# A change to a kernel

A Trainium2 kernel in raw Bass for eight cores. Each change is traced through the code before it is run; then its result is given, and at the end why.

## The inputs

From the reference program:

~~~python
kernel_name = 'mk_prb_d1_jaxref_1024_0112c8'
def setup_inputs(seed: int = 0):
    np.random.seed(seed)
    _w = jnp.asarray
    def _L0_attn_setup():
        import jax, jax.numpy as jnp
        import numpy as np
        B, T = (4, 2048)
        D_MODEL = 1024
        N_HEADS = 8
        HEAD_DIM = 256
        KV_LRANK = 64
        def _orthogonalize_per_head(w):
            chunks = w.reshape(N_HEADS, HEAD_DIM, D_MODEL)
            def ns(m):
                A = m @ m.T
                Bm = 1.5 * jnp.eye(HEAD_DIM, dtype=m.dtype) - 0.5 * A
                return Bm @ m
            return jax.vmap(ns)(chunks).reshape(w.shape)
        key = jax.random.key(seed)
        ks = jax.random.split(key, 6)
        def lin(k, out_dim, in_dim):
            bound = 1.0 / np.sqrt(in_dim)
            return jax.random.uniform(k, (out_dim, in_dim), jnp.float32, -bound, bound)
        Wq = _orthogonalize_per_head(lin(ks[0], N_HEADS * HEAD_DIM, D_MODEL))
        return {'x': jax.random.normal(ks[1], (B, T, D_MODEL), jnp.float32), 'Wq': Wq, 'Wkv_down': lin(ks[2], KV_LRANK, D_MODEL), 'Wk_up': lin(ks[3], N_HEADS * HEAD_DIM, KV_LRANK), 'Wv_up': lin(ks[4], N_HEADS * HEAD_DIM, KV_LRANK), 'Wo': lin(ks[5], D_MODEL, N_HEADS * HEAD_DIM)}
    _L0_attn_in = _L0_attn_setup()
    def _L0_ffn_setup():
        import jax, jax.numpy as jnp
        import numpy as np
        BLOCK = 16
        _GRID = jnp.array([0.0, 0.5, 1.0, 1.5, 2.0, 3.0, 4.0, 6.0], dtype=jnp.float32)
        _MID = jnp.array([0.25, 0.75, 1.25, 1.75, 2.5, 3.5, 5.0], dtype=jnp.float32)
        def fp4_quant_dequant(x):
            shape = x.shape
            xb = x.reshape(shape[:-1] + (shape[-1] // BLOCK, BLOCK))
            scale = jnp.max(jnp.abs(xb), axis=-1, keepdims=True) / 6.0
            scale = jnp.maximum(scale, jnp.float32(1e-12))
            xn = xb / scale
            idx = jnp.searchsorted(_MID, jnp.abs(xn))
            q = _GRID[idx] * jnp.sign(xn) * scale
            return q.reshape(shape)
        def fp4_linear(x, w):
            xq = fp4_quant_dequant(x)
            wq = fp4_quant_dequant(w)
            return jnp.einsum('bsk,nk->bsn', xq, wq)
        key = jax.random.key(seed)
        k1, k2, k3, k4 = jax.random.split(key, 4)
        H, I = (1024, 2816)
        x = jax.random.normal(k1, (4, 4096, H), dtype=jnp.float32)
        w_gate = jax.random.normal(k2, (I, H), dtype=jnp.float32) * 0.02
        w_up = jax.random.normal(k3, (I, H), dtype=jnp.float32) * 0.02
        w_down = jax.random.normal(k4, (H, I), dtype=jnp.float32) * 0.02
        return {'x': x, 'w_gate': w_gate, 'w_up': w_up, 'w_down': w_down}
    _L0_ffn_in = _L0_ffn_setup()
    _d = {
        "L0_attn_x": _L0_attn_in["x"],
        "L0_attn_Wq": _L0_attn_in["Wq"],
        "L0_attn_Wkv_down": _L0_attn_in["Wkv_down"],
        "L0_attn_Wk_up": _L0_attn_in["Wk_up"],
        "L0_attn_Wv_up": _L0_attn_in["Wv_up"],
        "L0_attn_Wo": _L0_attn_in["Wo"],
        "L0_ffn_w_gate": _L0_ffn_in["w_gate"],
        "L0_ffn_w_up": _L0_ffn_in["w_up"],
        "L0_ffn_w_down": _L0_ffn_in["w_down"],
    }
    _x0 = _d["L0_attn_x"]
    _d["L0_attn_x"] = jax.random.normal(jax.random.fold_in(jax.random.key(seed), 1), (4, 4096, 1024), dtype=_x0.dtype)
    del _x0
    return _d
~~~

## The kernel

This version passes the check below. Parts that the changes do not touch are left out, as marked.

~~~python
import numpy as np
import contextlib
import concourse.bass as bass
import concourse.mybir as mybir
from concourse.bass_utils import run_bass_kernel_spmd
F32 = mybir.dt.float32
BF16 = mybir.dt.bfloat16
AF = mybir.ActivationFunctionType
ALU = mybir.AluOpType
AX = mybir.AxisListType
D = 1024
TC = 2048
TB = 4096
NH, HD = 8, 256
DQ = NH * HD
LR = 64
IF = 2816
KC = D // 128
SCALE = 1.0 / 16.0
BOUND2 = (SCALE * 1.02) ** 2
GRID = 2.0 ** 19
SIX = 6.0 * GRID
KADD = 12.5 * 2.0 ** 38
SHRINK = 1.0 - 2.0 ** -22
HCH = [(0, 512), (512, 512), (1024, 512), (1536, 512), (2048, 512), (2560, 256)]
HGR = [(0, 1024), (1024, 1024), (2048, 768)]
ORD = [0, 2, 1, 3, 4, 5, 6, 7, 8, 9, 10, 11, 12, 13, 14, 15]
VO_AT = {4: 0, 5: 1, 6: 2, 7: 3}
LOADS = [("x", 0), ("x", 1), ("x", 2), ("x", 3), ("w", 0), ("w", 1), ("x", 4), ("x", 5), ("w", 2), ("w", 3),
         ("x", 6), ("x", 7), ("w", 4), ("w", 5), ("w", 6), ("w", 7)] + [("x", p) for p in range(8, 16)]
LOAD_OF = {v: m for m, v in enumerate(LOADS)}
JOBS = """T0 T1 K0 T2 T3 K1 W0 Q00 Q01 T4 T5 K2 Q02 W1 Q10 Q11 Q12 T6 T7 K3 Q03 Q13 W2 Q20 Q21 Q22 T8 Q23 W3 T9
          Q30 T10 K4 Q31 T11 Q32 T12 K5 Q33 T13 T14 K6 K7 T15 K8""".split()
KCH = [(512 * c, 512) for c in range(7)] + [(3584, 256), (3840, 256)]
KBANK = [6, 7, 6, 7, 6, 7, 6, 7, 7]
KLAST = [0, 1, 2, 3, 4, 5, 6, 8]
QGROUPS = [["Q00"], ["Q01"], ["Q02", "Q10"], ["Q11"], ["Q12", "Q03"], ["Q13", "Q20"], ["Q21"], ["Q22"],
           ["Q23", "Q30"], ["Q31"], ["Q32"], ["Q33"]]
QGROUP_OF = {q: g for g, qs in enumerate(QGROUPS) for q in qs}
UNITS = [("x", t, 0, D) for t in ORD[:2]]
KA = len(UNITS)
UNITS += [("g", i, 0, D) for i in range(22)] + [("u", i, 0, D) for i in range(22)]
K_GU = len(UNITS)
K_D = K_GU
UNITS += [("d", i, c0, cl) for i in range(8) for c0, cl in HGR]
KF = len(UNITS)
for _i in range(16):
    if _i >= 1 and _i + 1 < 16:
        UNITS.append(("x", ORD[_i + 1], 0, D))
    UNITS += [("h", _i, c0, cl) for c0, cl in HGR]
NU = len(UNITS)
UNIT_OF = {u[:3]: k for k, u in enumerate(UNITS)}
EARLY = UNIT_OF[("h", 1, 0)]
EVENTS = [(it, c) for it in range(16) for c in range(32)]
NE = len(EVENTS)
def mains_before(job):
    return sum({"K": 1, "Q": 1, "W": 2}.get(b[0], 0) for b in JOBS[:JOBS.index(job)])
def norms_before(job):
    return sum(1 for b in JOBS[:JOBS.index(job)] if b[0] in "KQ")
def norms_of(job):
    return norms_before(job) + 1
def att_units(it):
    n = KF - KA
    return range(KA + n * it // 16, KA + n * (it + 1) // 16)
def loads_before(k):
    return sum(1 for m in range(k % 3, k, 3) if m >= KA and UNITS[m][0] != "h")
def tokens_upto(k):
    return sum(1 for m in range(k + 1) if UNITS[m][0] == "x")
def at_once(k):
    return k == NU - 1 or (UNITS[k][:1] == ("h",) and UNITS[k][2] == HGR[2][0] and UNITS[k + 1][0] == "h")
class Count:
    def __init__(self):
        self.n = 0
    def up(self):
        self.n += 1
        return self.n
def build_program():
    nc = bass.Bass("TRN2", target_bir_lowering=False, dynamic_dma_scratch_size=8192)
    x_tok = nc.dram_tensor("x_tok", [16, 128, 2, D], F32, kind="ExternalInput").ap()
    Wq = nc.dram_tensor("Wq", [8, 128, 2, D], F32, kind="ExternalInput").ap()
    WkvT2 = nc.dram_tensor("WkvT2", [128, KC * 2 * LR], F32, kind="ExternalInput").ap()
    Wku = nc.dram_tensor("Wku", [128, 16 * LR], F32, kind="ExternalInput").ap()
    Wvu = nc.dram_tensor("Wvu", [128, 16 * LR], F32, kind="ExternalInput").ap()
    WoT = nc.dram_tensor("WoT", [4, 128, 4, D], F32, kind="ExternalInput").ap()
    Wg = nc.dram_tensor("Wg", [IF, D], F32, kind="ExternalInput").ap()
    Wu = nc.dram_tensor("Wu", [IF, D], F32, kind="ExternalInput").ap()
    Wd = nc.dram_tensor("Wd", [D, IF], F32, kind="ExternalInput").ap()
    constD = nc.dram_tensor("constD", [128, 168], F32, kind="ExternalInput").ap()
    o_out = nc.dram_tensor("o_out", [TC, D], F32, kind="ExternalOutput").ap()
    xq_scr = nc.dram_tensor("xq_scr", [TC, D], BF16, kind="Internal").ap()
    sums_scr = nc.dram_tensor("sums_scr", [16, 1024], F32, kind="Internal").ap()
    rcp_scr = nc.dram_tensor("rcp_scr", [16, 1024], F32, kind="Internal").ap()
    es = contextlib.ExitStack()
    def sem(name):
        return es.enter_context(nc.semaphore(name))
    def sems(name, n):
        return [sem(f"{name}{i}") for i in range(n)]
    def at(name, shape, dt, off):
        return nc.alloc_sbuf_tensor_at(name, shape, dt, offset=off)
    R0 = 8448
    WgT = at("WgT", [128, KC, IF], BF16, R0)
# ... lines 102 to 124 left out
    P = [at(f"P{i}", [128, D], BF16, R4 + 18432 + 2048 * i) for i in range(4)]
    xnb = [at(f"xnb{i}", [128, D], BF16, R4 + 18432 + 2048 * i) for i in range(4)]
    xo = [at(f"xo{i}", [128, D], F32, R4 + 18432 + 4096 * i) for i in range(2)]
    sraw = at("sraw", [128, 512], F32, R4 + 26624)
    hqo = wqo + [at("hqo2", [128, D], BF16, R4 + 28672)]
    st = [at(f"st{i}", [128, 2, 2, 6], F32, R4 + 26624 + 96 * i) for i in range(2)]
    mv = at("mv", [128, 32, 2], F32, R4 + 26816)
    sd = at("sd", [128, 32], F32, R4 + 27072)
    km = at("km", [128, 8], F32, R4 + 27200)
    qm = at("qm", [128, 12], F32, R4 + 27424)
    kmx = at("kmx", [128, 1], F32, R4 + 27264)
    qmx = at("qmx", [128, 1], F32, R4 + 27296)
    b2 = at("b2", [128, 1], F32, R4 + 27328)
    bs = at("bs", [128, 1], F32, R4 + 27360)
    diag = at("diag", [128, 8], F32, R4 + 27392)
    rbc = at("rbc", [128, 512], F32, R4 + 28672)
    sq = [at(f"sq{i}", [128, 512], BF16, R4 + 28672 + 1024 * i) for i in range(2)]
    xqT = [at(f"xqT{i}", [128, KC, 128], BF16, R4 + (30720, 26624)[i]) for i in range(2)]
    const = at("const", [128, 168], F32, R4 + 30720)
    ident = at("ident", [128, 128], BF16, R4 + 31392)
    sel = at("sel", [128, 32], BF16, R4 + 31648)
    selk = at("selk", [128, 128], BF16, R4 + 31712)
    ones = at("ones", [128, 128], F32, R4 + 31968)
    R5 = R4 + 32768
    powr = at("powr", [128, 4], F32, R5)
    negB = at("negB", [128, 4], F32, R5 + 32)
    rstd = at("rstd", [128, 32], F32, R5 + 64)
    nmr = at("nmr", [128, 32], F32, R5 + 192)
    bm2 = at("bm2", [128, 64, 2], F32, R5 + 320)
    bmgs = [at(f"bmg{i}", [128, 64], F32, (R5 + 832, R5 + 1088, R5 + 1536)[i]) for i in range(3)]
    rcp = at("rcp", [128, 64], F32, R2 + 16384)
    rs = at("rs", [128, 2, 8], F32, R5 + 1344)
    rrs = at("rrs", [128, 2, 8], F32, R5 + 1408)
    ps = es.enter_context(nc.psum_tensor("ps", [128, 8, 512], F32))
    psT = ps.bitcast(BF16)
    d_const, d_wkv, d_wku, d_wvu = [sem(n) for n in ("d_const", "d_wkv", "d_wku", "d_wvu")]
    d_x = sems("d_x", 7)
    d_xl, d_sl = sem("d_xl"), sem("d_sl")
    d_latn = sems("d_latn", 8)
    s_cast, s_wcast, s_qmax, s_kmax = [sem(n) for n in ("cast", "wcast", "qmax", "kmax")]
    d_woj = sems("d_woj", 4)
    d_win = sems("d_win", 3)
    d_qo = sems("d_qo", 2)
    d_ho = sems("d_ho", 3)
    d_sum, d_rs, d_rcp, d_rbc = [sem(n) for n in ("d_sum", "d_rs", "d_rcp", "d_rbc")]
    d_xqT = sems("d_xqT", 2)
    d_xo = sems("d_xo", 2)
    d_st = sems("d_st", 2)
    s_prep, s_con, s_mv, s_sd, s_nm, s_rs, s_apply, s_tr, s_trev = [
        sem(n) for n in ("prep", "con", "mv", "sd", "nm", "rs", "apply", "tr", "trev")]
    s_main, s_mainev, s_wab, s_wabev, s_sq, s_nrm = [
        sem(n) for n in ("main", "mainev", "wab", "wabev", "sq", "nrm")]
    s_b2, s_bs, s_diag, s_bb, s_negb = [sem(n) for n in ("b2", "bs", "diag", "bb", "negb")]
    s_sco, s_exp, s_av, s_sev, s_rec, s_ctx, s_vo, s_voev = [
        sem(n) for n in ("sco", "exp", "av", "sev", "rec", "ctx", "vo", "voev")]
    s_dv, s_w, s_mp, s_ma, s_q, s_f, s_xn = [sem(n) for n in ("dv", "w", "mp", "ma", "q", "f", "xn")]
    s_gu, s_sil, s_h, s_dn, s_out = [sem(n) for n in ("gu", "sil", "h", "dn", "out")]
    def tokens(t):
        return x_tok[t // 2, :, t % 2, :]
    def pair_landed(p):
        m = LOAD_OF[("x", p)]
        return d_x[m % 7], 16 * (m // 7 + 1)
    def unit_rows(k):
        kind, i, c0, cl = UNITS[k]
        if kind == "x":
            return tokens(i)
        return {"g": Wg, "u": Wu, "d": Wd}[kind][i * 128:(i + 1) * 128, c0:c0 + cl]
    def out_of(k):
        if k < KF:
            return wqo[k % 2], d_qo[k % 2], 16 * (k // 2)
        return hqo[(k - KF) % 3], d_ho[(k - KF) % 3], 16 * ((k - KF) // 3)
    def bmg(k):
        return bmgs[k % 3]
    N_MAIN = 9 + 16 + 8
    with nc.Block() as blk:
        @blk.sync
        def _(e):
            def load_part(m):
                kind, i = LOADS[m]
                if m >= 7:
                    before, b = LOADS[m - 7]
                    if before == "w":
                        e.wait_ge(s_cast, b + 1)
                    else:
                        e.wait_ge(s_apply, 2 * b + 2)
                        if b < KA:
                            e.wait_ge(s_xn, b + 1)
                if kind == "w":
                    e.dma_start(out=xr[m % 7][:, :, :], in_=Wq[i]).then_inc(d_x[m % 7], 16)
                elif i < 15:
                    e.dma_start(out=xr[m % 7][:, :, :], in_=x_tok[i]).then_inc(d_x[m % 7], 16)
                else:
                    e.dma_start(out=xr[m % 7][:, 0, :], in_=tokens(30)).then_inc(d_x[m % 7], 16)
                    e.dma_start(out=xr[m % 7][:, 1, :], in_=tokens(31)).then_inc(d_xl, 16)
            def load(k):
                if k > 2:
                    e.wait_ge(s_q, k - 2)
                e.dma_start(out=win[k % 3][:, 0:UNITS[k][3]], in_=unit_rows(k)).then_inc(d_win[k % 3], 16)
            def put(k):
                kind, i, c0, cl = UNITS[k]
                e.wait_ge(s_f, k + 1)
                buf, done, _ = out_of(k)
                if kind == "x":
                    e.dma_start(out=xq_scr[i * 128:(i + 1) * 128, :], in_=buf[:, :]).then_inc(done, 16)
                    return
                if kind == "g":
                    dst = WgT[:, :, i * 128:(i + 1) * 128]
                elif kind == "u":
                    dst = WuT[:, :, i * 128:(i + 1) * 128]
                elif kind == "d":
                    dst = WdT[:, c0 // 128:(c0 + cl) // 128, i * 128:(i + 1) * 128]
                else:
                    dst = hqT[i % 2][:, c0 // 128:(c0 + cl) // 128, :]
                e.dma_start(out=dst, in_=buf[:, 0:cl], transpose=True).then_inc(done, 16)
            def lat_transpose(c):
                e.wait_ge(s_mainev, mains_before(f"K{KLAST[c]}") + 1)
                e.dma_start(out=latN[:, c * 512:(c + 1) * 512].rearrange("p (k m) -> p k m", m=128)[:, :, 64:128],
                            in_=latT2[0:64, c * 512:(c + 1) * 512], transpose=True).then_inc(d_latn[c], 16)
            def load_xqT(i):
                t = ORD[i]
                _, done, before = out_of(UNIT_OF[("x", t, 0)])
                e.wait_ge(done, before + 16)
                e.dma_start(out=xqT[i % 2][:, :, :], in_=xq_scr[t * 128:(t + 1) * 128, :], transpose=True).then_inc(d_xqT[i % 2], 16)
            e.dma_start(out=const[:], in_=constD).then_inc(d_const, 16)
            for m in range(len(LOADS)):
# ... lines 250 to 258 left out
            e.wait_ge(s_wcast, 2)
            load(KA)
            put(1)
            load(KA + 1)
            load(KA + 2)
            for c in range(2, 8):
                lat_transpose(c)
            for k in range(KA, KF):
                if k == KA:
                    e.wait_ge(s_main, N_MAIN)
                if k == K_D:
# ... lines 270 to 278 left out
            for k in range(KF, NU):
                kind, i, c0, _ = UNITS[k]
                if kind == "h" and c0 == 0 and i >= 2:
                    e.wait_ge(s_dn, i - 1)
                if kind == "h" and c0 == 0 and k + 3 < NU and UNITS[k + 3][0] == "x":
                    load(k + 3)
                put(k)
# ... lines 286 to 292 left out
        def _(e):
# ... lines 294 to 296 left out
            e.memset(selk[:], 0.5).then_inc(s_prep, 1)
            e.memset(bm2[:, :, 1], 6e-12).then_inc(s_prep, 1)
            e.memset(latN[:].rearrange("p (k m) -> p k m", m=128)[:, :, 0:64], 1.0).then_inc(s_prep, 1)
            def rescale(k):
                F = UNITS[k][3]
                NB = F // 16
                dst, done, before = out_of(k)
                e.wait_ge(s_q, k + 1)
                if before:
                    e.wait_ge(done, before)
                e.tensor_tensor(out=dst[:, 0:F].rearrange("p (b w) -> p b w", w=16),
                                in0=Mb[k % 2][:, 0:F].rearrange("p (b w) -> p b w", w=16),
                                in1=bmg(k)[:, 0:NB].unsqueeze(2).broadcast_to([128, NB, 16]),
                                op=ALU.mult).then_inc(s_f, 1)
            def normal(k, src):
                c = UNITS[k][1]
                e.tensor_scalar(out=win[k % 3][:, :], in0=src, scalar1=nmr[:, c:c + 1], scalar2=rstd[:, c:c + 1],
                                op0=ALU.add, op1=ALU.mult).then_inc(s_xn, 1)
            e.wait_ge(s_prep, 6)
            def inverse_deviation(n, c0, cl):
                c = slice(c0, c0 + cl)
                e.wait_ge(s_mv, n + 1)
                e.tensor_scalar(out=sd[:, c], in0=mv[:, c, 1], scalar1=1e-5, scalar2=1.0, op0=ALU.add,
                                op1=ALU.mult).then_inc(s_sd, 1)
                e.tensor_scalar(out=nmr[:, c], in0=mv[:, c, 0], scalar1=-1.0, scalar2=1.0, op0=ALU.mult,
                                op1=ALU.mult).then_inc(s_nm, 1)
                e.wait_ge(s_sd, n + 1)
                e.tensor_tensor(out=rstd[:, c], in0=sd[:, c], in1=powr[:, 0:cl], op=ALU.pow).then_inc(s_rs, 1)
                e.wait_ge(s_nm, n + 1)
                e.wait_ge(s_rs, n + 1)
            def apply(t):
                if t >= 4:
                    e.wait_ge(s_tr, t - 3)
                e.tensor_scalar(out=xnb[t % 4][:, :], in0=xr[LOAD_OF[("x", t // 2)] % 7][:, t % 2, :],
                                scalar1=nmr[:, t:t + 1], scalar2=rstd[:, t:t + 1], op0=ALU.add,
                                op1=ALU.mult).then_inc(s_apply, 1)
            for p in range(15):
                inverse_deviation(p, 2 * p, 2)
                apply(2 * p)
                apply(2 * p + 1)
                if p < KA:
                    if p == 1:
                        e.wait_ge(s_wcast, 1)
                    normal(p, xr[LOAD_OF[("x", p)] % 7][:, 0, :])
            for t in (30, 31):
                inverse_deviation(t - 15, t, 1)
                apply(t)
            e.wait_ge(s_b2, 1)
            e.tensor_tensor(out=bs[:, :], in0=b2[:, :], in1=powr[:, 2:3], op=ALU.pow).then_inc(s_bs, 1)
            def load_wo(n):
                j, h = n // 2, 2 * (n % 2)
                e.dma_start(out=WoB[:, 4 * j + h:4 * j + h + 2, :], in_=WoT[j, :, h:h + 2, :]).then_inc(d_woj[j], 16)
            def sums_out(it):
                e.wait_ge(s_sev, it + 1)
                for a in range(2):
                    e.dma_start(out=sums_scr[it:it + 1, a * 512:(a + 1) * 512],
                                in_=sraw[64 * a:64 * a + 1, :]).then_inc(d_sum, 16)
            def sums_spread(it):
                e.wait_ge(d_sum, 32 * (it + 1))
                e.dma_start(out=rs[:, it % 2, :],
                            in_=sums_scr[it:it + 1, :].rearrange("o (p f) -> (o p) f", p=128)).then_inc(d_rs, 16)
            def inverse_out(it):
                e.wait_ge(s_rec, it + 1)
                e.dma_start(out=rcp_scr[it:it + 1, :].rearrange("o (p f) -> (o p) f", p=128),
                            in_=rrs[:, it % 2, :]).then_inc(d_rcp, 16)
            def inverse_spread(it):
                e.wait_ge(d_rcp, 16 * (it + 1))
                if it >= 1:
                    e.wait_ge(s_ctx, it)
                e.dma_start(out=rbc[0:64, :], in_=rcp_scr[it:it + 1, 0:512].broadcast_to([64, 512])).then_inc(d_rbc, 16)
                e.dma_start(out=rbc[64:128, :], in_=rcp_scr[it:it + 1, 512:1024].broadcast_to([64, 512])).then_inc(d_rbc, 16)
            def square(k):
                cl = UNITS[k][3]
                e.wait_ge(s_w, k + 1)
                if k >= 2:
                    e.wait_ge(s_f, k - 1)
                e.tensor_tensor(out=Mb[k % 2][:, 0:cl], in0=win[k % 3][:, 0:cl], in1=win[k % 3][:, 0:cl],
                                op=ALU.mult).then_inc(s_mp, 1)
            PIECES = {(0, 0): 0, (0, 1): 1, (0, 2): 2, (0, 3): 3, (1, 2): 4, (1, 3): 5, (2, 2): 6, (2, 3): 7}
            e.wait_ge(s_main, N_MAIN)
            e.dma_start(out=Wvu_b[:].rearrange("p c l -> p (c l)"), in_=Wvu).then_inc(d_wvu, 16)
            for it in range(16):
                for step, k in enumerate(att_units(it)):
                    if (it, step) in PIECES:
                        load_wo(PIECES[(it, step)])
                    if it >= 1 and step == 0:
                        sums_out(it - 1)
                    if it >= 1 and step == 1:
                        inverse_out(it - 1)
                    square(k)
                    if it >= 1 and step == 0:
                        sums_spread(it - 1)
                    if it >= 1 and step == 1:
                        inverse_spread(it - 1)
            sums_out(15)
            sums_spread(15)
            inverse_out(15)
            inverse_spread(15)
            e.wait_ge(s_av, 512)
            def load_xo(i):
                if i >= 2:
                    e.wait_ge(d_st[i % 2], 16 * (i // 2))
                e.dma_start(out=xo[i % 2][:, :], in_=tokens(ORD[i])).then_inc(d_xo[i % 2], 16)
            def store(i):
                t = ORD[i]
                e.wait_ge(s_out, i + 1)
                e.dma_start(out=o_out[t * 128:(t + 1) * 128, :], in_=xo[i % 2][:, :]).then_inc(d_st[i % 2], 16)
            load_xo(0)
            load_xo(1)
            for k in (KF - 2, KF - 1):
                e.wait_ge(out_of(k)[1], out_of(k)[2] + 16)
            for k in range(KF, NU):
                kind, i, c0, _ = UNITS[k]
                if k == KF + 2:
                    e.wait_ge(s_ctx, 16)
                if not at_once(k):
                    e.wait_ge(s_w, k + 2)
                rescale(k)
                if kind == "h" and c0 == 0 and i >= 2:
                    store(i - 2)
                if kind == "h" and c0 == HGR[1][0] and i >= 2:
                    load_xo(i)
                if kind == "h" and c0 == 0 and k + 3 < NU and UNITS[k + 3][0] == "x":
                    e.wait_ge(d_win[k % 3], 16 * (loads_before(k + 3) + 1))
                    normal(k + 3, win[k % 3][:, :])
            store(14)
            e.wait_ge(s_out, 16)
            e.dma_start(out=o_out[ORD[15] * 128:(ORD[15] + 1) * 128, 0:512], in_=xo[1][:, 0:512]).then_inc(d_st[1], 16)
            e.wait_ge(d_st[0], 128)
            e.wait_ge(d_st[1], 128)
        @blk.tensor
        def _(e):
            def transposes(p):
                for t in (2 * p, 2 * p + 1):
                    e.wait_ge(s_apply, t + 1)
                    if t >= 2:
                        e.wait_ge(s_trev, t - 1)
                    for c in range(KC):
                        mm = e.transpose(psT[:, 2 + t % 2, c * 128:(c + 1) * 128],
                                         xnb[t % 4][:, c * 128:(c + 1) * 128], ident[:, :])
                    mm.then_inc(s_tr, 1)
            def norm(job):
                r = norms_before(job)
                e.wait_ge(s_sq, r + 1)
                if job[0] == "K":
                    ci = int(job[1:])
                    if 2 <= ci < 8:
                        e.wait_ge(s_kmax, ci - 1)
                    c0, cl = KCH[ci]
                    s0 = c0 % 512
                    e.matmul(ps[:, KBANK[ci], s0:s0 + cl], selk[:, :], sq[r % 2][:, 0:cl],
                             start=True, stop=True).then_inc(s_nrm, 1)
                else:
                    j, g = int(job[1]), QGROUP_OF[job]
                    if g >= 2:
                        e.wait_ge(s_qmax, g - 1)
                    e.matmul(ps[32 * j:32 * j + 32, 4 + g % 2, :], sel[:, :], sq[r % 2][:, :],
                             start=True, stop=True).then_inc(s_nrm, 1)
            def main(job, w, c0, cl):
                n = mains_before(job)
                if n >= 2:
                    e.wait_ge(s_mainev, n - 1)
                for kc in range(KC):
                    mm = e.matmul(ps[:, n % 2, 0:cl], w(kc), xnT[:, kc, c0:c0 + cl],
                                  start=(kc == 0), stop=(kc == KC - 1))
                mm.then_inc(s_main, 1)
# ... lines 463 to 481 left out
            def keep_running(n):
                for _ in range(n):
                    e.matmul(ps[:, 7, 0:128], selk[:, :], ident[:, :], start=True, stop=True)
            IDLE = {"T0": 64, "T1": 16, "K0": 16, "W0": 32, "T2": 16}
            last = None
# ... lines 487 to 508 left out
            def scores(ev):
                it, c = EVENTS[ev]
                qc, j = it // 4, it % 4
                for a in range(2):
                    r = slice(64 * a, 64 * a + 64)
                    mm = e.matmul(ps[:, 2 * (ev % 2) + a, :], latT2[r, c * 128:(c + 1) * 128],
                                  qT[r, j, qc * 512:(qc + 1) * 512], start=True, stop=True)
                mm.then_inc(s_sco, 1)
            def wvo(it, n, m):
                j, b = VO_AT[it], 4 + 2 * ((it + 1) % 2)
                if n == 0 and m == 0:
                    e.wait_ge(d_wvu, 16)
                    e.wait_ge(d_woj[j], 32)
                    e.wait_ge(s_ctx, it)
                for h in range(2):
                    hc = (2 * j + h) * 2 + m
                    mm = e.matmul(ps[h * 64:(h + 1) * 64, b + n, :], Wvu_b[:, hc, :],
                                  WoB[:, hc, n * 512:(n + 1) * 512], start=(m == 0), stop=(m == 1))
                if n == 1 and m == 1:
                    mm.then_inc(s_vo, 1)
            def context(ev):
                it, c = EVENTS[ev]
                if c == 0 and it >= 2:
                    e.wait_ge(s_ctx, it - 1)
                if c == 0 and it - 1 in VO_AT:
                    e.wait_ge(s_voev, VO_AT[it - 1] + 1)
                if it == 0 and c % 4 == 0:
                    e.wait_ge(d_latn[c // 4], 16)
                b = 4 + 2 * (it % 2)
# ... lines 538 to 545 left out
            e.wait_ge(s_diag, 1)
            e.matmul(ps[:, 6, 0:8], ones[:, :], diag[:, :], start=True, stop=True).then_inc(s_bb, 1)
            for ev in range(2, NE + 2):
                e.wait_ge(s_exp, ev - 1)
# ... lines 550 to 552 left out
                it, c = EVENTS[ev - 2]
                if it in VO_AT and 27 <= c < 31:
                    wvo(it, (c - 27) // 2, (c - 27) % 2)
            def gate_up(t):
# ... lines 557 to 621 left out
        def _(e):
            e.preload_act_table(AF.Exp)
            def evict_t(p):
                for t in (2 * p, 2 * p + 1):
                    e.wait_ge(s_tr, t + 1)
                    e.activation(out=xnT[:, :, t * 128:(t + 1) * 128],
                                 in_=psT[:, 2 + t % 2, :].rearrange("p (c n) -> p c n", c=KC),
                                 func=AF.Identity).then_inc(s_trev, 1)
            def evict_main(job, dst, cl):
                n, r = mains_before(job), norms_before(job)
                src = ps[:, n % 2, 0:cl]
                e.wait_ge(s_main, n + 1)
                if r >= 2:
                    e.wait_ge(s_nrm, r - 1)
                e.activation(out=sq[r % 2][:, 0:cl], in_=src, func=AF.Square).then_inc(s_sq, 1)
                e.activation(out=dst, in_=src, func=AF.Identity).then_inc(s_mainev, 1)
            def evict_wab(job):
                n, j = mains_before(job), int(job[1])
                for half in range(2):
                    e.wait_ge(s_main, n + half + 1)
                    e.activation(out=Wab[:, j, 4 * half:4 * half + 4, :].rearrange("p k m -> p (k m)"),
                                 in_=ps[:, (n + half) % 2, :], func=AF.Identity).then_inc(s_mainev, 1)
            def square(k):
                cl = UNITS[k][3]
                e.wait_ge(s_w, k + 1)
                if k >= 2:
                    e.wait_ge(s_f, k - 1)
                e.activation(out=Mb[k % 2][:, 0:cl], in_=win[k % 3][:, 0:cl], func=AF.Square).then_inc(s_ma, 1)
            for job in JOBS:
# ... lines 651 to 663 left out
                    j, qc = int(job[1]), int(job[2])
                    evict_main(job, qT[:, j, qc * 512:(qc + 1) * 512], 512)
            e.wait_ge(s_negb, 1)
            for ev in range(NE):
                src = ps[:, 2 * (ev % 2):2 * (ev % 2) + 2, :]
                it, c = EVENTS[ev]
                g = 32 * it + c
                if g >= 4:
                    e.wait_ge(s_av, g - 3)
                e.wait_ge(s_sco, ev + 1)
                j = it % 4
                e.activation(out=P[g % 4][:, :].rearrange("p (c n) -> p c n", c=2), in_=src, func=AF.Exp,
                             bias=negB[:, j:j + 1], scale=SCALE).then_inc(s_exp, 1)
                if c == 1 and it - 1 in VO_AT:
                    j = VO_AT[it - 1]
                    e.wait_ge(s_vo, j + 1)
                    e.activation(out=Wvo[:, j, :].rearrange("p (c n) -> p c n", c=2),
                                 in_=ps[:, 6 - 2 * (j % 2):8 - 2 * (j % 2), :], func=AF.Identity).then_inc(s_voev, 1)
            e.preload_act_table(AF.Silu)
            def silu(i, g):
                for ci in (2 * g, 2 * g + 1):
                    cg, cl = 6 * i + ci, HCH[ci][1]
                    e.wait_ge(s_gu, cg + 1)
                    if cg >= 2:
                        e.wait_ge(s_h, cg - 1)
                    e.activation(out=gs[cg % 2][:, 0:cl], in_=ps[:, 2 * (cg % 3), 0:cl], func=AF.Silu).then_inc(s_sil, 1)
            for i in range(16):
                k1 = UNIT_OF[("h", i, 0)]
                if k1 == EARLY:
                    silu(i, 0)
                if UNITS[k1 - 1][0] == "x":
                    square(k1 - 1)
                if k1 != EARLY:
                    silu(i, 0)
                silu(i, 1)
                square(k1)
                silu(i, 2)
                square(k1 + 1)
                square(k1 + 2)
        @blk.vector
        def _(v):
            dv = Count()
            def blocks(k):
                F = UNITS[k][3]
                return win[k % 3][:, 0:F].rearrange("p (b w) -> p b w", w=16)
            def block_max(k):
                NB = UNITS[k][3] // 16
                v.tensor_reduce(out=bm2[:, 0:NB, 0], in_=blocks(k), axis=AX.X, op=ALU.max,
                                apply_absolute_value=True).then_inc(s_dv, 1)
                if k >= 3:
                    v.wait_ge(s_f, k - 2)
                v.wait_ge(s_dv, dv.up())
                v.tensor_reduce(out=bmg(k)[:, 0:NB], in_=bm2[:, 0:NB, :], axis=AX.X, op=ALU.max).then_inc(s_dv, 1)
                v.wait_ge(s_dv, dv.up())
                v.reciprocal(rcp[:, 0:NB], bmg(k)[:, 0:NB]).then_inc(s_dv, 1)
                return dv.up()
            def to_unit(k, ready):
                NB = UNITS[k][3] // 16
                v.wait_ge(s_dv, ready)
                v.scalar_tensor_tensor(out=blocks(k), in0=blocks(k), scalar=-SHRINK * SIX,
                                       in1=rcp[:, 0:NB].unsqueeze(2).broadcast_to([128, NB, 16]),
                                       op0=ALU.mult, op1=ALU.mult).then_inc(s_w, 1)
            def to_grid_up(k):
                F = UNITS[k][3]
                if KA <= k < KF:
                    v.wait_ge(s_mp, k - KA + 1)
                else:
                    v.wait_ge(s_ma, k + 1 if k < KA else KA + k - KF + 1)
                v.scalar_tensor_tensor(out=win[k % 3][:, 0:F], in0=Mb[k % 2][:, 0:F], scalar=KADD,
                                       in1=win[k % 3][:, 0:F], op0=ALU.add, op1=ALU.add).then_inc(s_dv, 1)
                return dv.up()
            def to_grid_down(k, up):
                F = UNITS[k][3]
                v.wait_ge(s_dv, up)
                v.scalar_tensor_tensor(out=Mb[k % 2][:, 0:F], in0=Mb[k % 2][:, 0:F], scalar=KADD,
                                       in1=win[k % 3][:, 0:F], op0=ALU.add, op1=ALU.subtract).then_inc(s_q, 1)
            def to_grid(k):
                to_grid_down(k, to_grid_up(k))
            def from_grid(k):
                F = UNITS[k][3]
                NB = F // 16
                dst, done, before = out_of(k)
                v.wait_ge(s_q, k + 1)
                if before:
                    v.wait_ge(done, before)
                v.scalar_tensor_tensor(out=dst[:, 0:F].rearrange("p (b w) -> p b w", w=16),
                                       in0=Mb[k % 2][:, 0:F].rearrange("p (b w) -> p b w", w=16),
                                       scalar=1.0 if UNITS[k][0] == "x" else 1.0 / (SIX * SIX),
                                       in1=bmg(k)[:, 0:NB].unsqueeze(2).broadcast_to([128, NB, 16]),
                                       op0=ALU.mult, op1=ALU.mult).then_inc(s_f, 1)
            def key_norms(c):
                v.wait_ge(s_nrm, norms_of(f"K{KLAST[c]}"))
                v.tensor_reduce(out=km[:, c:c + 1], in_=ps[:, 6 + c % 2, :], axis=AX.X, op=ALU.max).then_inc(s_kmax, 1)
            def query_norms(g):
                v.wait_ge(s_nrm, norms_of(QGROUPS[g][-1]))
                v.tensor_reduce(out=qm[:, g:g + 1], in_=ps[:, 4 + g % 2, :], axis=AX.X, op=ALU.max).then_inc(s_qmax, 1)
            def statistics(n, p, tiles):
                for a in tiles:
                    for hf in range(2):
                        v.bn_stats(out=st[n % 2][:, a, hf, :],
                                   in_=xr[LOAD_OF[("x", p)] % 7][:, a, hf * 512:(hf + 1) * 512]).then_inc(s_dv, 1)
                        dv.up()
                v.wait_ge(s_dv, dv.n)
                for a in tiles[:-1]:
                    v.bn_aggr(out=mv[:, 2 * p + a, :], in_=st[n % 2][:, a, :, :]).then_inc(s_dv, 1)
                    dv.up()
                v.bn_aggr(out=mv[:, 2 * p + tiles[-1], :], in_=st[n % 2][:, tiles[-1], :, :]).then_inc(s_mv, 1)
            def pair(p):
                v.wait_ge(*pair_landed(p))
                v.wait_ge(s_dv, dv.n)
                if p >= 2:
                    v.wait_ge(s_mv, p - 1)
                statistics(p, p, (0, 1))
            def cast(j):
                for h in (2 * j, 2 * j + 1):
                    m = LOAD_OF[("w", h)]
                    v.wait_ge(d_x[m % 7], 16 * (m // 7 + 1))
                    if j >= 2:
                        v.wait_ge(s_main, mains_before(f"W{j - 2}") + 2)
                    v.tensor_copy(out=Wq_b[j % 2][:, 2 * (h % 2):2 * (h % 2) + 2, :], in_=xr[m % 7][:, :, :]).then_inc(s_cast, 1)
            def token_unit(k):
                v.wait_ge(s_xn, k + 1)
                to_unit(k, block_max(k))
                v.wait_ge(s_w, k + 1)
                v.tensor_tensor(out=Mb[k % 2][:, :], in0=win[k % 3][:, :], in1=win[k % 3][:, :],
                                op=ALU.mult).then_inc(s_ma, 1)
                to_grid(k)
                from_grid(k)
# ... lines 792 to 823 left out
            pair(11)
            query_norms(6)
            pair(12)
            query_norms(7)
            pair(13)
            pair(14)
            query_norms(8)
            v.wait_ge(*pair_landed(15))
            v.wait_ge(s_dv, dv.n)
            v.wait_ge(s_mv, 14)
            statistics(15, 15, (0,))
            v.wait_ge(d_xl, 16)
            v.wait_ge(s_mv, 15)
            statistics(16, 15, (1,))
            key_norms(4)
            query_norms(9)
            token_unit(1)
            query_norms(10)
            key_norms(5)
            query_norms(11)
            v.wait_ge(d_win[KA % 3], 16 * (loads_before(KA) + 1))
            to_unit(KA, block_max(KA))
            key_norms(6)
            key_norms(7)
            v.wait_ge(s_kmax, 8)
            v.wait_ge(s_qmax, len(QGROUPS))
            v.tensor_reduce(out=kmx[:, :], in_=km[:, :], axis=AX.X, op=ALU.max).then_inc(s_dv, 1)
            dv.up()
            v.tensor_reduce(out=qmx[:, :], in_=qm[:, :], axis=AX.X, op=ALU.max).then_inc(s_dv, 1)
            v.wait_ge(s_dv, dv.up())
            v.tensor_scalar(out=b2[:, :], in0=qmx[:, :], scalar1=kmx[:, 0:1], scalar2=BOUND2,
                            op0=ALU.mult, op1=ALU.mult).then_inc(s_b2, 1)
            v.wait_ge(s_bs, 1)
            v.tensor_scalar(out=diag[:, :], in0=const[:, 0:8], scalar1=bs[:, 0:1], scalar2=-1.0,
                            op0=ALU.mult, op1=ALU.mult).then_inc(s_diag, 1)
            v.wait_ge(s_bb, 1)
            v.tensor_reduce(out=negB[:, :], in_=ps[:, 6, 0:8].rearrange("p (j a) -> p j a", a=2), axis=AX.X,
                            op=ALU.min).then_inc(s_negb, 1)
            def sums_evict(it):
                v.wait_ge(s_av, 32 * (it + 1))
                if it >= 1:
                    v.wait_ge(d_sum, 32 * it)
                v.tensor_copy(out=sraw[:, :], in_=ps[:, 5 + 2 * (it % 2), :]).then_inc(s_sev, 1)
            def recip(it):
                v.wait_ge(d_rs, 16 * (it + 1))
                v.reciprocal(rrs[:, it % 2, :], rs[:, it % 2, :]).then_inc(s_rec, 1)
            def context_evict(it):
                qc, j = it // 4, it % 4
                v.wait_ge(d_rbc, 32 * (it + 1))
                v.tensor_tensor(out=qT[:, j, qc * 512:(qc + 1) * 512], in0=ps[:, 4 + 2 * (it % 2), :], in1=rbc[:, :],
                                op=ALU.mult).then_inc(s_ctx, 1)
            for it in range(16):
                for step, k in enumerate(att_units(it)):
                    if k == KA:
                        continue
                    v.wait_ge(d_win[k % 3], 16 * (loads_before(k) + 1))
                    inverted = block_max(k)
                    up = to_grid_up(k - 1)
                    if k - 2 >= KA:
                        from_grid(k - 2)
                    to_grid_down(k - 1, up)
                    if it >= 1 and step == 0:
                        sums_evict(it - 1)
                    if it >= 1 and step == 1:
                        recip(it - 1)
                    if it >= 1 and step == 3:
                        context_evict(it - 1)
                    to_unit(k, inverted)
            up = to_grid_up(KF - 1)
            from_grid(KF - 2)
            to_grid_down(KF - 1, up)
            from_grid(KF - 1)
            sums_evict(15)
            def add(i):
                v.wait_ge(s_dn, i + 1)
                v.wait_ge(d_xo[i % 2], 16 * (i // 2 + 1))
                v.tensor_tensor(out=xo[i % 2][:, :].rearrange("p (c n) -> p c n", c=2),
                                in0=xo[i % 2][:, :].rearrange("p (c n) -> p c n", c=2), in1=ps[:, 6:8, :],
                                op=ALU.add).then_inc(s_out, 1)
            def products(k):
                _, i, g0, _ = UNITS[k]
                for ci in (g0 // 512, g0 // 512 + 1):
                    cg = 6 * i + ci
                    c0, cl = HCH[ci]
                    v.wait_ge(s_sil, cg + 1)
                    v.tensor_tensor(out=win[k % 3][:, c0 - g0:c0 - g0 + cl], in0=gs[cg % 2][:, 0:cl],
                                    in1=ps[:, 2 * (cg % 3) + 1, 0:cl], op=ALU.mult).then_inc(s_h, 1)
            for k in range(KF, NU):
                kind, i, g0, _ = UNITS[k]
                if kind == "x":
                    if k + 1 == EARLY:
                        products(EARLY)
                    v.wait_ge(s_xn, tokens_upto(k))
                else:
                    if k != EARLY:
                        products(k)
                    v.wait_ge(s_h, 6 * i + g0 // 512 + 2)
                inverted = block_max(k)
                if k > KF and not at_once(k - 1):
                    to_grid(k - 1)
                to_unit(k, inverted)
                if k == KF:
                    recip(15)
                if k == KF + 1:
                    context_evict(15)
                if kind == "h" and g0 == 0 and i >= 2:
                    add(i - 2)
                if at_once(k):
                    to_grid(k)
            add(14)
            v.wait_ge(d_xo[1], 16 * 8)
            for n in range(2):
                v.wait_ge(s_dn, 16 + n)
                v.tensor_tensor(out=xo[1][:, n * 512:(n + 1) * 512], in0=xo[1][:, n * 512:(n + 1) * 512],
                                in1=ps[:, n, :], op=ALU.add).then_inc(s_out, 1)
    es.close()
    return nc
def make_inputs(inputs):
    x = np.asarray(inputs["L0_attn_x"], np.float32)
# ... lines 943 to 956 left out
    def rows(w, n):
        return np.ascontiguousarray(w.reshape(-1, n, 128, w.shape[1]).transpose(0, 2, 1, 3))
    shared = dict(
        Wq=rows(Wq, 2), WkvT2=rows(np.concatenate([Wkv.T, Wkv.T], 1), 8).reshape(128, -1),
# ... lines 961 to 964 left out
    for c in range(8):
# ... lines 966 to 970 left out
        in_maps.append(m)
    return in_maps
def kernel(**inputs):
    in_maps = make_inputs(inputs)
    nc = build_program()
    res = run_bass_kernel_spmd(nc, in_maps, core_ids=list(range(8)))
    out = np.empty((4, TB, D), np.float32)
    for c in range(8):
        b, hf = c // 2, c % 2
        out[b, hf * TC:(hf + 1) * TC] = np.asarray(res.results[c]["o_out"], np.float32)
    return out
~~~

## The check

Each version is built for the chip and then run in the instruction-level simulator with its race detector on. The run must end, and the outputs must be finite and agree with the reference within bounds. A version can fail by a data race, a semaphore race, a deadlock, NaN or inf, wrong values, a read of memory that it has not written, or a refusal by the build. The simulator fills memory that was never written with NaN and refuses most reads of bytes that still belong to an earlier tile. The race detector takes semaphore waits and drains, with what follows from them, as order. Queue order serves between TensorE's matmuls and transposes, except in the row-tile case below; on another engine it does not order a compute instruction's write after an earlier compute instruction's read, whatever the distance. It also counts as data races, when nothing orders them, two engines on one PSUM bank and 32-partition quadrant, reads included; two matmuls from different row tiles of one tiling mode into one bank and quadrant; and two Pool instructions in which different Q7 cores both read or both write the same 16 partitions, the cores being counted from each operand's start partition. A wait on an engine's compute instruction covers its earlier compute instructions. Most reads of SBUF or PSUM bytes last written under another tensor's name are refused, padding included.

## Change 1, to the kernel above

~~~diff
--- before.py
+++ after.py
@@ -178,6 +178,7 @@
     s_sco, s_exp, s_av, s_sev, s_rec, s_ctx, s_vo, s_voev = [
         sem(n) for n in ("sco", "exp", "av", "sev", "rec", "ctx", "vo", "voev")]
     s_dv, s_w, s_mp, s_ma, s_q, s_f, s_xn = [sem(n) for n in ("dv", "w", "mp", "ma", "q", "f", "xn")]
+    s_bm, s_cl = sem("bm"), sem("cl")
     s_gu, s_sil, s_h, s_dn, s_out = [sem(n) for n in ("gu", "sil", "h", "dn", "out")]
     def tokens(t):
         return x_tok[t // 2, :, t % 2, :]
@@ -372,6 +373,13 @@
                     e.wait_ge(s_f, k - 1)
                 e.tensor_tensor(out=Mb[k % 2][:, 0:cl], in0=win[k % 3][:, 0:cl], in1=win[k % 3][:, 0:cl],
                                 op=ALU.mult).then_inc(s_mp, 1)
+            def clamp(k):
+                NB = UNITS[k][3] // 16
+                if k >= 3:
+                    e.wait_ge(s_f, k - 2)
+                e.wait_ge(s_bm, k - KA)
+                e.tensor_scalar(out=bmg(k)[:, 0:NB], in0=bm2[:, 0:NB, 0], scalar1=6e-12, scalar2=1.0, op0=ALU.max,
+                                op1=ALU.mult).then_inc(s_cl, 1)
             PIECES = {(0, 0): 0, (0, 1): 1, (0, 2): 2, (0, 3): 3, (1, 2): 4, (1, 3): 5, (2, 2): 6, (2, 3): 7}
             e.wait_ge(s_main, N_MAIN)
             e.dma_start(out=Wvu_b[:].rearrange("p c l -> p (c l)"), in_=Wvu).then_inc(d_wvu, 16)
@@ -383,6 +391,8 @@
                         sums_out(it - 1)
                     if it >= 1 and step == 1:
                         inverse_out(it - 1)
+                    if k > KA:
+                        clamp(k)
                     square(k)
                     if it >= 1 and step == 0:
                         sums_spread(it - 1)
@@ -717,6 +727,14 @@
                 v.wait_ge(s_dv, dv.up())
                 v.reciprocal(rcp[:, 0:NB], bmg(k)[:, 0:NB]).then_inc(s_dv, 1)
                 return dv.up()
+            def unit_max(k):
+                v.tensor_reduce(out=bm2[:, 0:UNITS[k][3] // 16, 0], in_=blocks(k), axis=AX.X, op=ALU.max,
+                                apply_absolute_value=True).then_inc(s_bm, 1)
+            def inverse(k):
+                NB = UNITS[k][3] // 16
+                v.wait_ge(s_cl, k - KA)
+                v.reciprocal(rcp[:, 0:NB], bmg(k)[:, 0:NB]).then_inc(s_dv, 1)
+                return dv.up()
             def to_unit(k, ready):
                 NB = UNITS[k][3] // 16
                 v.wait_ge(s_dv, ready)
@@ -877,10 +895,11 @@
                     if k == KA:
                         continue
                     v.wait_ge(d_win[k % 3], 16 * (loads_before(k) + 1))
-                    inverted = block_max(k)
-                    up = to_grid_up(k - 1)
+                    unit_max(k)
                     if k - 2 >= KA:
                         from_grid(k - 2)
+                    up = to_grid_up(k - 1)
+                    inverted = inverse(k)
                     to_grid_down(k - 1, up)
                     if it >= 1 and step == 0:
                         sums_evict(it - 1)
~~~

### Trace

1. The diff, hunk by hunk.
 - New semaphores s_bm and s_cl.
 - Pool gains clamp(k): it reads bm2[:, 0:NB, 0], writes bmg(k), waits s_f and s_bm, and increments s_cl.
 - In Pool's attention loop, clamp(k) goes in for k > KA, after sums_out / inverse_out and before square(k).
 - Vector gains unit_max(k), which writes bm2[..., 0] and increments s_bm, and inverse(k), which waits s_cl, reads bmg(k), writes rcp and increments s_dv.
 - In Vector's attention loop, block_max is replaced by unit_max, from_grid(k-2) moves ahead of to_grid_up(k-1), and inverse(k) follows to_grid_up(k-1), before to_grid_down, sums_evict, recip and context_evict.

2. Constants. KA = 2. UNITS holds 2 token units, 44 g/u units and 8*3 = 24 d units, so KF = 70 and KF - KA = 68. att_units(0) = range(2, 6). att_units(1) starts at 2 + 68//16 = 6 and ends at 2 + 136//16 = 10, so it is 6..9. att_units(15) is range(2 + 63, 70) = 65..69.

3. Is clamp's instruction legal? It is a Pool tensor_scalar, fp32 from SBUF to SBUF, with two immediates. bm2[:, 0:NB, 0] has a step of 2 elements, 8 bytes. No PSUM operand appears; the Trainium skill forbids Pool PSUM. The value is max(blockmax, 6e-12) * 1.0, which equals the old reduction over the pair with the 6e-12 column. Values agree.

4. Is bm2 safe between Vector and Pool? unit_max(3) follows block_max(2), whose second reduction (the bm2 reader) was waited on through s_dv before the reciprocal. For k = 4, unit_max(4) overwrites what clamp(3) read. Vector passed `v.wait_ge(s_cl, k - KA)` with value 1 in trip 3, so the read is over. clamp(3) waits s_bm >= 1 and clamp(4) waits s_bm >= 2, matching one increment per trip. Closed by the s_cl wait.

5. Is bmg safe? clamp(3) writes bmgs[0], last used by unit 0. `e.wait_ge(s_f, k - 2)` gives s_f >= 1, which is from_grid(0), and that covers Vector's earlier reciprocal. clamp(6) waits s_f >= 4, so from_grid(3) is over; it is issued in trip 5. The readers, inverse(k) and the later from_grid(k), sit behind the s_cl wait. Closed.

6. Is rcp safe now that the s_dv waits of block_max are gone? inverse(k) overwrites what to_unit(k-1) reads. Just before it, to_grid_up(k-1) waits `s_mp` >= k - KA, i.e. square(k-1), and square(k-1) waited s_w >= k, i.e. to_unit(k-1). The order carries through. to_unit(k) waits the s_dv value inverse returned. Closed.

7. Do the s_dv counts stay right? In trip 3 to_grid_up takes value n+1 and inverse n+2. to_grid_down waits n+1, to_unit waits n+2. Both increments come from Vector, whose queue the Trainium skill calls strict FIFO, and unit_max no longer touches s_dv, nor does it call dv.up(). Counts agree.

8. Does the moved from_grid(k-2) still have its inputs? It waits s_q >= k-1, set by to_grid_down(k-2) in trip k-1, and reads Mb[k % 2]. Pool's square(k) overwrites that buffer only after s_f >= k-1, which is this from_grid. Its output wait is on Sync's put(k-4). No dependence on trip k's clamp, so this closes.

9. Can the first iteration run? Trip 3: Vector does unit_max(3), s_bm = 1; to_grid_up(2) waits s_mp >= 1, met by Pool's square(2), which precedes clamp(3). Pool then passes clamp(3), s_cl = 1; inverse(3) goes on, to_unit(3) sets s_w = 4, and Pool's square(3) proceeds. Trips 4 and 5 go the same way, ending with s_bm = 3, s_cl = 3. With it = 0 neither sums_out nor inverse_out runs, so these trips complete.

10. Trip it = 1, step 0, k = 6. Question: does Pool reach clamp(6) before Vector needs it? Pool's order is `if it >= 1 and step == 0: sums_out(it - 1)`, then `clamp(k)`, then square(6). sums_out(0) begins with `e.wait_ge(s_sev, it + 1)`, that is s_sev >= 1.
 Vector's order is unit_max(6), from_grid(4), to_grid_up(5), `inverted = inverse(k)`, to_grid_down(5), then `if it >= 1 and step == 0: sums_evict(it - 1)`.
 inverse(6) waits s_cl >= 4, but s_cl is 3 until clamp(6). The increment of s_sev to 1 comes from sums_evict(0), whose `v.tensor_copy(out=sraw...)` lies behind inverse(6) on Vector.

11. Is there another way out? s_sev is incremented in the printed lines only by sums_evict, and s_cl only by clamp. Pool's sums_out(0) wait stands on Pool's own instruction stream ahead of clamp(6), and an engine does not pass a wait. So Pool waits for sums_evict(0), which waits behind inverse(6), which waits for clamp(6), which waits behind sums_out(0). The cycle is closed on every schedule. In the old order block_max needed nothing from Pool's trip k, so sums_evict was reachable; to_grid_up(5) needs only square(5), already done in the previous trip.

12. The neighbour at step 1, k = 7, has the same shape: inverse_out(0) waits s_rec >= 1 before clamp(7), while recip(0) sits on Vector behind inverse(7). It would stop too, were the first cycle absent. recip(0) itself further depends on d_rs from sums_spread, which Pool issues in step 0 after square(6).

13. The left-out lines: context, down, gate_up and wab run on the tensor queue and are partly hidden; none can supply s_cl, since clamp is defined and called only in the printed Pool code, and s_cl appears nowhere in the hidden passing code as it is new.

14. Weighing. The accesses of bm2, bmg, rcp and Mb in the first iteration are ordered, so no race shows before trip 6. At k = 6 Pool stands at s_sev >= 1 and Vector at s_cl >= 4 with s_cl = 3, with no escape and no timing dependence. The forecast is a deadlock at the first unit of the second attention iteration.

Verdict before the run: it deadlocks (chance of passing: 2 in 100).

### Result

The version deadlocked.

~~~text
DeadlockException: Deadlock detected!
simulate(): machine quiescent with 5 timeline(s) still parked — deadlock:
  Core 0: PL waits for DVE, DVE waits for PL.
  Core 0: PL is stuck at I-901 (EventSemaphore, just before kernel.py:353): sev (Sem170) is 0 and must be >= 1. DVE I-11474 (TensorCopy, kernel.py:884) would add 1, but comes 5 instructions after I-11469, where DVE is stuck; 15 more instructions would add to it.
  Core 0: DVE is stuck at I-11469 (EventSemaphore, just before kernel.py:736): cl (Sem183) is 3 and must be >= 4. PL I-906 (TensorScalarPtr, kernel.py:381) would add 1, but comes 5 instructions after I-901, where PL is stuck; 63 more instructions would add to it.
  Core 0: PE is stuck at I-3211 (EventSemaphore, just before kernel.py:550): ctx (Sem172) is 0 and must be >= 1. DVE I-11517 (TensorTensor, kernel.py:891) would add 1, but comes 48 instructions after I-11469, where DVE is stuck; 15 more instructions would add to it.
  Core 0: ACT is stuck at I-9332 (EventSemaphore, just before kernel.py:685): sco (Sem167) is 67 and must be >= 68. PE I-3218 (Matmult, kernel.py:524) would add 1, but comes 7 instructions after I-3211, where PE is stuck; 444 more instructions would add to it.
  Core 0: SP is stuck at I-209 (EventSemaphore, just before kernel.py:223): q (Sem179) is 5 and must be >= 6. DVE I-11472 (TensorScalarPtr, kernel.py:756) would add 1, but comes 3 instructions after I-11469, where DVE is stuck; 126 more instructions would add to it.
~~~

## Trying a fix

Step 10 found this cycle: Pool's stop at sev 0, needing 1, is sums_out(0); Vector's stop at cl 3, needing 4, is inverse(6). Step 12's inverse_out case is the same slip. Issuing clamp(k) ahead of both calls cures both; the PE, ACT and SP stops follow from Vector's.

~~~diff
--- before.py
+++ after.py
@@ -388,10 +388,10 @@
                     if (it, step) in PIECES:
                         load_wo(PIECES[(it, step)])
+                    if k > KA:
+                        clamp(k)
                     if it >= 1 and step == 0:
                         sums_out(it - 1)
                     if it >= 1 and step == 1:
                         inverse_out(it - 1)
-                    if k > KA:
-                        clamp(k)
                     square(k)
                     if it >= 1 and step == 0:
~~~

clamp(6) needs only unit_max(6) and from_grid(3), so inverse(6) and sums_evict(0) can follow; at step 1, clamp(7) likewise frees recip(0), whose sums_spread(0) is already issued. Counts and buffers stay as they were. The remaining risk is a race hidden by the deadlock, such as to_grid_down waiting for s_dv while inverse's later increment is in flight; Vector's queue order should cover it. Chance of passing: 88 in 100.

The patched version passed the check.

The run confirms that the cycle is gone at both steps and that no race lay hidden behind it; the patched version was not run on a chip. The patch cures the fault and keeps the whole change. It holds neither `sums_out` nor `inverse_out` behind anything new: `sums_evict` and `recip`, for which they wait, already stand behind `inverse(k)` on Vector, and that waits for `clamp(k)`. The calls after the loop have no `clamp` behind them, so no other printed place needs mending.

## Why change 1 failed

The deciding rule, from the code and the message, is that an instruction behind an unmet wait on its engine does not issue. The kernel before the change was protected because `block_max` needed no Pool result of trip k, so Vector could reach `sums_evict` and `recip` while Pool stood at its waits. A chip would be expected to hang too (not run): the Trainium skill, in "Debugging Trainium Hangs", lists an unsatisfiable set of semaphore waits among the usual causes.

The trace in hindsight. The forecast reached the real cause; steps 10 and 11 decided it, and they hold. Recounted: KF = 70; `att_units(1)` = 6..9; clamps run for k = 3..69, 67 in all, which fits 3 done, one due and 63 more. Step 12's second stop was not reached by the failing run; it follows from the printed order. Step 13 sets the left-out lines aside soundly as far as s_cl goes, since s_cl is new and only `clamp` increments it. The failing run's message says nothing of steps 4 to 8; the patched version keeps the accesses and waits they rest on, and it passed the check.

To carry over. When part of one engine's chain moves to another engine inside a loop, list both engines' waits and increments for the first trip that takes each branch, and check that the handed-over instruction stands before any wait whose increment lies behind its result.
